# A change to a kernel

A Trainium2 kernel in Tile for eight cores. Each change is traced through the code before it is run; then its result is given, and at the end why.

## The inputs

From the reference program:

~~~python
kernel_name = 'mk_cond_resid_d1_seqx_r2_855ae6'
def setup_float32(seed: int=0):
    np.random.seed(seed)
    _w = jnp.asarray
    def _rec_inputs():
        import jax
        import jax.numpy as jnp
        _rk = jax.random.key(0)
        x = -0.000125 + 0.9999 * jax.random.normal(jax.random.fold_in(_rk, 1), (8, 512, 1024), jnp.float32)
        _lenS = 512 - jax.random.randint(jax.random.fold_in(_rk, 7), (8,), 0, max(1, 512 // 4) + 1, jnp.int32)
        _lenS2 = 512 - jax.random.randint(jax.random.fold_in(_rk, 8), (8,), 0, max(1, 512 // 4) + 1, jnp.int32)
        cond_2048 = 7.82532e-05 + 0.0100527 * jax.random.normal(jax.random.fold_in(_rk, 11), (8, 1024), jnp.float32)
        return (x, cond_2048)
    x, cond_2048 = _rec_inputs()
    def _L0_cond_setup():
        import jax, jax.numpy as jnp
        import numpy as np
        NUM_BLOCKS = 8
        NUM_LAYERS = 4
        EPS = 1e-06
        key = jax.random.key(0)
        ks = jax.random.split(key, 6)
        B, S, H = (4, 2048, 1024)
        inputs = jax.random.normal(ks[0], (B, S, H), dtype=jnp.float32)
        query_vectors = jax.random.normal(ks[1], (NUM_LAYERS, H), dtype=jnp.float32) * 0.01
        lim = float(np.sqrt(6.0 / (H + H)))
        Wk = jax.random.uniform(ks[2], (H, H), minval=-lim, maxval=lim, dtype=jnp.float32)
        Wo = jax.random.uniform(ks[3], (H, H), minval=-lim, maxval=lim, dtype=jnp.float32)
        rms_weight = jnp.ones((H,), dtype=jnp.float32)
        ln_gamma = jnp.ones((H,), dtype=jnp.float32)
        ln_beta = jnp.zeros((H,), dtype=jnp.float32)
        return {'inputs': inputs, 'layer_idx': 1, 'rms_weight': rms_weight, 'query_vectors': query_vectors, 'Wk': Wk, 'Wo': Wo, 'ln_gamma': ln_gamma, 'ln_beta': ln_beta}
    _L0_cond_all = _L0_cond_setup()
    _L0_cond_in = {k: v for k, v in _L0_cond_all.items() if k in ('rms_weight', 'Wk', 'Wo', 'ln_gamma', 'ln_beta')}
    del _L0_cond_all
    return {'x': x, 'cond_2048': cond_2048, 'L0_cond_rms_weight': _L0_cond_in['rms_weight'], 'L0_cond_Wk': _L0_cond_in['Wk'], 'L0_cond_Wo': _L0_cond_in['Wo'], 'L0_cond_ln_gamma': _L0_cond_in['ln_gamma'], 'L0_cond_ln_beta': _L0_cond_in['ln_beta']}
def setup_inputs():
    return {k: jnp.asarray(v).astype(jnp.bfloat16) for k, v in setup_float32(0).items()}
~~~

## The kernel

This version passes the check below.

~~~python
import concourse.bass as bass
from concourse import mybir
from concourse.libnrt import PhysicalAddress, get_dma_mask_from_physical, logical_to_physical_core_id
BF = mybir.dt.bfloat16
F32 = mybir.dt.float32
ALU = mybir.AluOpType
ACTF = mybir.ActivationFunctionType
AX = mybir.AxisListType
ET = mybir.EngineType
H8 = ("core_a", "core_b", "hbm")
WAVES = [(0, 1), (1, 3)]
def input_shard_spec():
    return {
        "x": ("core_a", ("core_b", "hbm"), None),
        "L0_cond_Wk": (H8, None),
        "L0_cond_Wo": (H8, None),
        "L0_cond_rms_weight": (H8,),
        "cond_2048": (None, H8),
    }
def _phys(arm, rank):
    base = arm.logical - arm.logical % 8
    return logical_to_physical_core_id(base + rank, arm.node_id_4, trn_type="TRN2")
def _mask(arm, src, dst):
    return get_dma_mask_from_physical(_phys(arm, src), _phys(arm, dst))
def _count(arm, ranks):
    return sum(bin(_mask(arm, k, 0)).count("1") for k in ranks)
def kernel(tc, ins, outs):
    nc = tc.nc
    x, out = ins["x"], outs[0]
    G8 = [list(range(8))]
    V, S, T_, P, Y = nc.vector, nc.scalar, nc.tensor, nc.gpsimd, nc.sync
    with tc.sbuf_pool(name="sb", bufs=1) as sb, \
         tc.psum_pool(name="ps", bufs=1) as ps, \
         tc.manual_schedule(engines={ET.PE, ET.DVE, ET.Activation, ET.Pool, ET.SP}):
        NW = len(WAVES)
        NT = [nt for _, nt in WAVES]
        MM = [16 * nt for nt in NT]
        OO = [8 * nt for nt in NT]
        xt = [sb.tile([128, 1024], BF, name=f"xt{t}") for t in range(4)]
        wk = sb.tile([128, 1024], BF, name="wk")
        wo = sb.tile([128, 1024], BF, name="wo")
        qv = sb.tile([128, 1], BF, name="qv")
        rw = sb.tile([128, 1], BF, name="rw")
        gm = sb.tile([128, 1024], BF, name="gm")
        be = sb.tile([128, 1024], BF, name="be")
        gs = sb.tile([48, 128], BF, name="gs")
        rall = [sb.tile([128, 8, 8, 2 * NT[w]], BF, name=f"rall{w}") for w in range(NW)]
        wall = sb.tile([128, 8, 8], F32, name="wall")
        stall = [sb.tile([8, 2 * MM[w]], F32, name=f"stall{w}") for w in range(NW)]
        pall = [sb.tile([MM[w], 8, 256], BF, name=f"pall{w}") for w in range(NW)]
        buf = [sb.tile([128, 7, 1024], BF, name=f"buf{t}") for t in range(4)]
        zer = sb.tile([128, 512], BF, name="zer")
        ind = sb.tile([128, 2], BF, name="ind")
        ident = sb.tile([128, 128], BF, name="ident")
        onesf = sb.tile([128, 1], F32, name="onesf")
        mean1 = sb.tile([128, 1], BF, name="mean1")
        ones8 = sb.tile([8, 128], F32, name="ones8")
        half = sb.tile([48, 128], BF, name="half")
        epsf = sb.tile([128, 1], F32, name="epsf")
        gamma, beta = ins["L0_cond_ln_gamma"], ins["L0_cond_ln_beta"]
        H0, H1, HA = slice(0, 512), slice(512, 1024), slice(0, 1024)
        V.memset(zer[:], 0.0)
        ppid = P.partition_id()
        tpid = T_.partition_id()
        def ldx(t):
            Y.dma_start(out=xt[t][:], in_=x[t, :, :])
        def ldrow(dst, vec, hs=HA):
            Y.dma_start(out=dst[:, hs], in_=vec[hs].partition_broadcast(128))
        SEND0 = 8
        shared = [t[:] for t in rall + stall + pall + buf + [wall]]
        with tc.collective(replica_groups=G8, shared_outs=shared, sems=SEND0 + 1 + 4 * 8) as cc:
            Y.dma_start(out=xt[0][:, H0], in_=x[0, :, H0])
            S.dma_start(out=xt[0][:, H1], in_=x[0, :, H1])
            Y.dma_start(out=wk[:, H0], in_=ins["L0_cond_Wk"][:, H0])
            S.dma_start(out=wk[:, H1], in_=ins["L0_cond_Wk"][:, H1])
            Y.dma_start(out=wo[:], in_=ins["L0_cond_Wo"][:, :])
            ldrow(gm, gamma)
            S.preload_act_table_set("natural_log_exp_and_others")
            Y.dma_start(out=qv[:], in_=ins["cond_2048"][1:2, :].rearrange("a p -> p a"))
            Y.dma_start(out=rw[:], in_=ins["L0_cond_rms_weight"][:].rearrange("(p a) -> p a", a=1))
            pid = Y.partition_id()
            Y.dma_start(out=gs[:], in_=gamma[bass.ds(pid * 128, 128)].partition_broadcast(48))
            V.memset(ind[:], 0.0)
            V.memset(ind[0:64, 0:1], 1.0)
            V.memset(ind[64:128, 1:2], 1.0)
            V.memset(onesf[:], 1.0)
            V.memset(mean1[:], -1.0 / 1024)
            V.memset(epsf[:], 1e-6)
            V.memset(ones8[:], 1.0)
            V.memset(half[:], 0.5)
            P.memset(ident[:], 0.0)
            P.affine_select(out=ident[:], in_=ident[:], pattern=[[-1, 128]], base=0, channel_multiplier=1,
                            compare_op=ALU.not_equal, fill=1.0)
            icat = [sb.tile([MM[w], MM[w] + OO[w]], BF, name=f"icat{w}") for w in range(NW)]
            io = [icat[w][:, MM[w]:] for w in range(NW)]
            def consts(w):
                m, O = MM[w], OO[w]
                P.tensor_copy(icat[w][:, 0:m], ident[0:m, 0:m])
                P.tensor_scalar(icat[w][:, m:m + O], ident[0:m, bass.ds((ppid // 4) * O, O)], 2.0, None, ALU.mult)
            nbank = [0]
            def psum(bank, shape=(128, 512), dt=F32):
                nbank[0] += 1
                return ps.tile(list(shape), dt, name=f"ps{nbank[0]}", offset=2048 * bank)
            Yh = [None] * 4
            def newY(t):
                Yh[t] = [psum(2 * (t % 2))[:], psum(2 * (t % 2) + 1)[:]]
            rsb = [sb.tile([128, 8, 2 * NT[w]], BF, name=f"rs{w}") for w in range(NW)]
            xc = [sb.tile([128, 1024], BF, name=f"xc{t}") for t in range(4)]
            xg = [sb.tile([128, 1024], BF, name=f"xg{t}") for t in range(4)]
            xb = [sb.tile([128, 1024], BF, name=f"xb{t}") for t in range(4)]
            xT = [sb.tile([128, 8, 128], BF, name=f"xT{t}") for t in range(4)]
            o = [sb.tile([128, 1024], BF, name=f"o{t}") for t in range(4)]
            rsum = sb.tile([128, 4], F32, name="rsum")
            xx = sb.tile([128, 4], F32, name="xx")
            rstd = sb.tile([128, 4], F32, name="rstd")
            junk = sb.tile([128, 1024], BF, name="junk")
            junka = sb.tile([128, 1024], BF, name="junka")
            W = [dict() for _ in WAVES]
            wkT = sb.tile([128, 8, 128], BF, name="wkT")
            woT = sb.tile([128, 8, 129], BF, name="woT")
            wos = sb.tile([128, 8], F32, name="wos")
            wq = sb.tile([128, 1], F32, name="wq")
            def warm(n, pt):
                for _ in range(n):
                    T_.matmul(pt[:], lhsT=zer[:, 0:128], rhs=zer[:], start=True, stop=True)
            def bsum(w, i, pt, cs=range(8)):
                t0, nt = WAVES[w]
                v = pt[:, 0:16 * nt].rearrange("p (c f) -> p c f", c=8)
                for c in cs:
                    T_.matmul(v[:, c, 2 * i:2 * i + 2], lhsT=xt[t0 + i][:, 128 * c:128 * c + 128], rhs=ind[:],
                              start=True, stop=True)
            def rsend(w, pt):
                V.tensor_copy(rsb[w][:].rearrange("p c f -> p (c f)"), pt[:, 0:16 * NT[w]])
                xchg(w, rall[w][:].rearrange("p r c f -> p r (c f)"), rsb[w][:].rearrange("p c f -> p (c f)"),
                     "R p f -> S p R f")
            def prep_sum(t):
                if t < 3:
                    V.tensor_scalar(junk[:], xt[t][:], -1.0 / 1024, 0.0, ALU.mult, ALU.add, accum_out=rsum[:, t:t + 1])
                else:
                    S.activation(junka[:], xt[t][:], ACTF.Identity, scale=-1.0 / 1024, accum_out=rsum[:, t:t + 1])
            def xtrans(t, bank, eng):
                tx = psum(bank, (128, 8, 128), BF)
                wtrans(xc[t], tx)
                eng(xT[t][:], tx[:])
            def gram(t, bank):
                gp = psum(bank)
                for c in range(8):
                    T_.matmul(gp[:, 0:128], lhsT=xT[t][:, c, :], rhs=xT[t][:, c, :], start=(c == 0), stop=(c == 7))
                return gp
            def gdiag(t, gp):
                jd = sb.tile([128, 128], BF, name=f"jd{t}")
                V.scalar_tensor_tensor(jd[:], gp[:, 0:128], 1.0, ident[:], ALU.mult, ALU.mult, accum_out=xx[:, t:t + 1])
            bst = sb.tile([128, 2, 6], F32, name="bst")
            bmv = sb.tile([128, 2], F32, name="bmv")
            def prep_bn():
                V.bn_aggr(bmv[:], bst[:])
                V.tensor_scalar(rsum[:, 0:1], bmv[:, 0:1], -1.0, None, ALU.mult)
                V.tensor_scalar(xx[:, 0:1], bmv[:, 1:2], 1024.0, None, ALU.mult)
            def prep_c(t):
                V.tensor_scalar(xc[t][:], xt[t][:], rsum[:, t:t + 1], None, ALU.add)
            def prep_g(t):
                V.tensor_tensor(out=xg[t][:], in0=xc[t][:], in1=gm[:], op=ALU.mult)
            def prep_b(t, hs=HA):
                V.tensor_tensor(out=xb[t][:, hs], in0=xt[t][:, hs], in1=be[:, hs], op=ALU.add)
            nx = [0]
            def xchg(k, dst, src, pat):
                inc = cc.remote_dma_broadcast_einops(dst, src, remote_sem=cc.sems[k], repeat=pat,
                                                     local_sem=cc.sems[6])
                cc.wait_inc(cc.sems[k], inc, acquire=[dst])
                nx[0] += 1
            def wtrans(src, tp, cs=range(8)):
                for c in cs:
                    T_.transpose(tp[:, c, :], src[:, 128 * c:128 * c + 128], ident[:])
            def wsums(sp):
                for c in range(8):
                    T_.matmul(sp[:, c:c + 1], lhsT=wo[:, 128 * c:128 * c + 128], rhs=mean1[:], start=True, stop=True)
            def wsend(sp):
                V.tensor_copy(wos[:], sp[:, 0:8])
                xchg(7, wall[:], wos[:], "R p f -> S p R f")
            def wsumred():
                V.tensor_reduce(out=wsm[:], in_=wall[:].rearrange("p r c -> p c r"), axis=AX.X, op=ALU.add)
                V.tensor_copy(woT[:, :, 128], wsm[:])
            wsm = sb.tile([128, 8], F32, name="wsm")
            def kmm(w, bank):
                m = MM[w]
                kp = psum(bank)
                for c in range(8):
                    T_.matmul(kp[:, 0:m], lhsT=wkT[:, c, :], rhs=rall[w][:, :, c, :], start=(c == 0), stop=(c == 7))
                return kp
            def rpack(w):
                m = MM[w]
                rT = sb.tile([128, 8, m], BF, name=f"rT{w}")
                V.tensor_copy(rT[:].rearrange("p c (r f) -> p c r f", r=8), rall[w][:].rearrange("p r c f -> p c r f"))
                W[w]["rT"] = rT
            def ksq(w, kp):
                m = MM[w]
                k = sb.tile([128, m], F32, name=f"k{w}")
                sq = sb.tile([128, m], F32, name=f"sq{w}")
                if w == 0:
                    V.tensor_copy(k[:], kp[:, 0:m])
                    rpack(w)
                    V.tensor_tensor(out=sq[:], in0=k[:], in1=k[:], op=ALU.mult)
                else:
                    S.copy(k[:], kp[:, 0:m])
                return k, sq
            def smm(w, k, sq, bank):
                m = MM[w]
                sp = psum(bank)
                T_.matmul(sp[0:1, m:2 * m], lhsT=wq[:], rhs=k[:], start=True, stop=True)
                T_.matmul(sp[0:1, 0:m], lhsT=onesf[:], rhs=sq[:], start=True, stop=True)
                return sp
            def stcopy(w, sp):
                m = MM[w]
                st = sb.tile([1, 2 * m], F32, name=f"st{w}")
                if w == 0:
                    V.tensor_copy(st[:], sp[0:1, 0:2 * m])
                else:
                    S.copy(st[:], sp[0:1, 0:2 * m])
                xchg(2 + w, stall[w][:], st[:], "R p f -> S (R p) f")
            def pmm(w, bank):
                m = MM[w]
                pp = psum(bank)
                for c in range(8):
                    T_.matmul(pp[0:m, 0:129], lhsT=W[w]["rT"][:, c, :], rhs=woT[:, c, :], start=(c == 0), stop=(c == 7))
                return pp
            def plcopy(w, pp):
                m = MM[w]
                pl = sb.tile([m, 256], BF, name=f"pl{w}")
                V.tensor_scalar(pl[:, 0:128], pp[0:m, 0:128], pp[0:m, 128:129], None, ALU.add)
                V.tensor_tensor(out=pl[:, 128:256], in0=pl[:, 0:128], in1=gs[0:m, :], op=ALU.mult)
                xchg(4 + w, pall[w][:], pl[:], "R p f -> S p R f")
            def scmm(w, bank):
                m, O = MM[w], OO[w]
                sp = psum(bank)
                T_.matmul(sp[:, 0:2 * O].rearrange("p (k f) -> p k f", k=2), lhsT=ones8[:],
                          rhs=stall[w][:].rearrange("p (k f) -> p k f", k=2)[:, :, bass.ds((tpid // 4) * O, O)],
                          start=True, stop=True)
                return sp
            def own(w, ap, i):
                return ap.rearrange("p (q t j) -> p t q j", q=4, t=NT[w])[:, i]
            def softmax(w, sp):
                O, nt = OO[w], NT[w]
                ri = sb.tile([128, O], F32, name=f"ri{w}")
                S.activation(ri[:], sp[:, 0:O], ACTF.Ln, scale=1.0 / 1024, bias=epsf[:])
                S.activation(ri[:], ri[:], ACTF.Exp, scale=-0.5)
                s = sb.tile([128, nt, 8], F32, name=f"s{w}")
                V.tensor_tensor(out=s[:].rearrange("p t (q j) -> p q t j", q=4),
                                in0=sp[:, O:2 * O].rearrange("p (q t j) -> p q t j", q=4, t=nt),
                                in1=ri[:].rearrange("p (q t j) -> p q t j", q=4, t=nt), op=ALU.mult)
                nm = sb.tile([128, nt], F32, name=f"nm{w}")
                V.tensor_reduce(out=nm[:], in_=s[:], axis=AX.X, op=ALU.max, negate=True)
                W[w].update(s=s, nm=nm, e=[None] * nt, rc=[None] * nt, A=[None] * nt)
            def soft(w, i, gap=lambda: None):
                m, t = MM[w], WAVES[w][0] + i
                e = sb.tile([128, 8], F32, name=f"e{t}")
                es = sb.tile([128, 1], F32, name=f"es{t}")
                S.activation(e[:], W[w]["s"][:, i, :], ACTF.Exp, bias=W[w]["nm"][:, i:i + 1], accum_out=es[:])
                gap()
                t1 = sb.tile([m, 8], F32, name=f"tm{t}")
                aw = sb.tile([m, 1], F32, name=f"aw{t}")
                V.scalar_tensor_tensor(t1[:].rearrange("p (q j) -> p q j", q=4), e[0:m, :].rearrange("p (q j) -> p q j", q=4),
                                       1.0, own(w, io[w], i), ALU.mult, ALU.mult, accum_out=aw[:])
                rc = sb.tile([128, 1], F32, name=f"rc{t}")
                V.reciprocal(rc[:], es[:])
                A = sb.tile([m, 128], BF, name=f"A{t}")
                V.tensor_scalar(A[:], half[0:m, :], aw[:], rc[0:m, :], ALU.mult, ALU.mult)
                W[w]["e"][i], W[w]["rc"][i], W[w]["A"][i] = e, rc, A
            def ptrans(w, banks):
                m, O = MM[w], OO[w]
                n = 8 // len(banks)
                PT = sb.tile([128, 8, m + O], BF, name=f"PT{w}")
                for i, b in enumerate(banks):
                    pt = psum(b)
                    v = pt[:, 0:n * (m + O)].rearrange("p (c f) -> p c f", c=n)
                    for c in range(n):
                        T_.matmul(v[:, c, :], lhsT=pall[w][:, n * i + c, 0:128], rhs=icat[w][:], start=True, stop=True)
                    S.copy(PT[:, n * i:n * i + n, :], v)
                W[w]["PT"] = PT
            def gmm(w, bank):
                m, O = MM[w], OO[w]
                gp = psum(bank)
                PT = W[w]["PT"]
                for c in range(8):
                    T_.matmul(gp[0:m, 0:O], lhsT=PT[:, c, 0:m], rhs=PT[:, c, m:m + O], start=(c == 0), stop=(c == 7))
                G = sb.tile([m, O], BF, name=f"G{w}")
                S.activation(G[:], gp[0:m, 0:O], ACTF.Copy, scale=0.5)
                W[w]["G"] = G
            def dmm(w, i, bank):
                m, O = MM[w], OO[w]
                PT, t = W[w]["PT"], WAVES[w][0] + i
                dp = psum(bank)
                for c in range(8):
                    T_.matmul(dp[:, 0:8].rearrange("p (q j) -> p q j", q=4), lhsT=xT[t][:, c, :],
                              rhs=own(w, PT[:, c, m:m + O], i), start=(c == 0), stop=False)
                return dp
            def agmm(w, i, dp):
                T_.matmul(dp[:, 0:8].rearrange("p (q j) -> p q j", q=4), lhsT=W[w]["A"][i][:],
                          rhs=own(w, W[w]["G"][:], i), start=False, stop=True)
            def rstds(w, i, dp):
                t = WAVES[w][0] + i
                tt = slice(t, t + 1)
                e, rc = W[w]["e"][i], W[w]["rc"][i]
                v1 = sb.tile([128, 1], F32, name=f"v1{t}")
                v2 = sb.tile([128, 1], F32, name=f"v2{t}")
                jk = sb.tile([128, 8], F32, name=f"jk{t}")
                V.scalar_tensor_tensor(jk[:], dp[:, 0:8], rc[:], e[:], ALU.mult, ALU.mult,
                                       accum_out=v1[:])
                V.tensor_scalar(v2[:], v1[:], xx[:, tt], 0.0, ALU.add, ALU.max)
                S.activation(rstd[:, tt], v2[:], ACTF.Ln, scale=1.0 / 1024, bias=epsf[:])
                S.activation(rstd[:, tt], rstd[:, tt], ACTF.Exp, scale=-0.5)
            def pre(t, reps=1):
                for k in range(reps):
                    for h in range(2):
                        T_.matmul(Yh[t][h], lhsT=ident[:], rhs=xg[t][:, 512 * h:512 * h + 512], start=True,
                                  stop=(k < reps - 1))
            def addp(w, t):
                At = W[w]["A"][t - WAVES[w][0]][:]
                for h in range(2):
                    T_.matmul(Yh[t][h], lhsT=At, rhs=pall[w][:, 4 * h:4 * h + 4, 128:256], start=False, stop=True)
            def final(t):
                rv = rstd[:, t:t + 1]
                V.scalar_tensor_tensor(o[t][:, H0], Yh[t][0], rv, xb[t][:, H0], ALU.mult, ALU.add)
                yh = sb.tile([128, 512], BF, name=f"yh{t}")
                S.activation(yh[:], Yh[t][1], ACTF.Identity, scale=rv)
                V.tensor_tensor(out=o[t][:, H1], in0=yh[:], in1=xb[t][:, H1], op=ALU.add)
            def sem(t, r):
                return cc.sems[SEND0 + 8 * t + r]
            def pieces(t, r):
                return ((H0, sem(t, 1)), (H1, cc.sems[SEND0 + 32])) if r == 1 and t == 0 else ((HA, sem(t, r)),)
            def send(t):
                for arm in tc.SwitchCoreId([ET.Pool], n=256):
                    r = arm.logical % 8
                    if r == 0:
                        continue
                    pa = PhysicalAddress.from_phys(_phys(arm, 0), node_id=arm.node_id_4)
                    for hs, sm_ in pieces(t, r):
                        cc.remote_dma(buf[t][:, r - 1, hs], o[t][:, hs], remote_sem=sm_, pid=pa.pnc,
                                      routing_id=pa.rid, dma_engine_mask=_mask(arm, r, 0), local_sem=sem(t, 0))
            def arrive(t):
                for arm in tc.SwitchCoreId([ET.Pool], n=256):
                    if arm.logical % 8 == 0:
                        for k in range(1, 8):
                            for hs, sm_ in pieces(t, k):
                                cc.wait_inc(sm_, _count(arm, [k]), acquire=[buf[t][:, k - 1, hs]])
            def sent():
                for arm in tc.SwitchCoreId([ET.Pool], n=256):
                    r = arm.logical % 8
                    if r != 0:
                        for t in range(4):
                            cc.wait_inc(sem(t, 0), len(pieces(t, r)) * _count(arm, [r]),
                                        acquire_for_writing=[o[t][:]], block_collective=True)
            def rows(t, r):
                return out[4 * (r // 4) + t, 128 * (r % 4):128 * (r % 4) + 128, :]
            def store(t):
                for arm in tc.SwitchCoreId([ET.SP], n=256):
                    if arm.logical % 8 != 0:
                        continue
                    for hs in (H0, H1):
                        Y.dma_start(out=rows(t, 0)[:, hs], in_=o[t][:, hs])
                    for r in (1, 2, 4, 5, 6, 3, 7):
                        for hs in ((H0, H1) if r == 1 and t == 0 else (HA,)):
                            Y.dma_start(out=rows(t, r)[:, hs], in_=buf[t][:, r - 1, hs])
            wp = psum(6)
            warm(2, wp)
            bp = psum(5)
            bsum(0, 0, bp, range(4))
            V.bn_stats(bst[:, 0, :], xt[0][:, H0])
            warm(1, wp)
            bsum(0, 0, bp, range(4, 8))
            rsend(0, bp)
            V.memset(xt[1][0:1, 0:1], 0.0)
            ldx(1)
            V.bn_stats(bst[:, 1, :], xt[0][:, H1])
            warm(1, wp)
            tka, tkb = psum(4, (128, 8, 128), BF), psum(7, (128, 8, 128), BF)
            wtrans(wk, tka, range(4))
            S.copy(wkT[:, 0:4, :], tka[:, 0:4, :])
            wtrans(wk, tkb, range(4, 8))
            V.tensor_copy(wkT[:, 4:8, :], tkb[:, 4:8, :])
            V.memset(xt[2][0:1, 0:1], 0.0)
            ldx(2)
            ws = psum(6)
            wsums(ws)
            wsend(ws)
            prep_bn()
            V.tensor_tensor(out=wq[:], in0=qv[:], in1=rw[:], op=ALU.mult)
            kp = kmm(0, 5)
            k, sq = ksq(0, kp)
            V.memset(xt[3][0:1, 0:1], 0.0)
            ldx(3)
            ta, tb = psum(4, (128, 8, 128), BF), psum(7, (128, 8, 128), BF)
            wtrans(wo, ta, range(4))
            S.copy(woT[:, 0:4, 0:128], ta[:, 0:4, :])
            wtrans(wo, tb, range(4, 8))
            V.tensor_copy(woT[:, 4:8, 0:128], tb[:, 4:8, :])
            sp = smm(0, k, sq, 6)
            stcopy(0, sp)
            consts(0)
            wsumred()
            prep_c(0)
            prep_g(0)
            tx = psum(4, (128, 8, 128), BF)
            wtrans(xt[0], tx)
            S.copy(xT[0][:], tx[:])
            pp = pmm(0, 5)
            plcopy(0, pp)
            V.memset(be[0:1, 0:1], 0.0)
            ldrow(be, beta)
            sc = scmm(0, 6)
            b1 = psum(4)
            for i in range(2):
                bsum(1, i, b1)
            newY(0)
            pre(0)
            bsum(1, 2, b1)
            softmax(0, sc)
            soft(0, 0)
            rsend(1, b1)
            ptrans(0, (7,))
            gmm(0, 5)
            dp = dmm(0, 0, 6)
            agmm(0, 0, dp)
            addp(0, 0)
            prep_sum(1)
            prep_c(1)
            rstds(0, 0, dp)
            consts(1)
            rpack(1)
            prep_b(0)
            kp = kmm(1, 5)
            k, sq = ksq(1, kp)
            S.activation(sq[:], k[:], ACTF.Square)
            tx1 = psum(4, (128, 8, 128), BF)
            wtrans(xc[1], tx1)
            final(0)
            sp = smm(1, k, sq, 7)
            stcopy(1, sp)
            send(0)
            pp = pmm(1, 6)
            S.copy(xT[1][:], tx1[:])
            plcopy(1, pp)
            arrive(0)
            store(0)
            prep_g(1)
            warm(1, psum(2))
            sc = scmm(1, 7)
            softmax(1, sc)
            gr = gram(1, 5)
            soft(1, 0, lambda: gdiag(1, gr))
            prep_sum(2)
            prep_c(2)
            ptrans(1, (4, 6))
            newY(1)
            pre(1)
            gmm(1, 7)
            dp = dmm(1, 0, 5)
            agmm(1, 0, dp)
            addp(1, 1)
            rstds(1, 0, dp)
            prep_b(1)
            for t in range(1, 4):
                if t < 3:
                    tx = psum(4, (128, 8, 128), BF)
                    wtrans(xc[t + 1], tx)
                final(t)
                send(t)
                arrive(t)
                store(t)
                if t < 3:
                    soft(1, t)
                    S.copy(xT[t + 1][:], tx[:])
                    prep_g(t + 1)
                    gr = gram(t + 1, 6)
                    if t == 1:
                        prep_sum(3)
                    prep_b(t + 1)
                    dp = dmm(1, t, 5 + 2 * (t % 2))
                    agmm(1, t, dp)
                    gdiag(t + 1, gr)
                    rstds(1, t, dp)
                    newY(t + 1)
                    pre(t + 1)
                    addp(1, t + 1)
                    if t == 1:
                        prep_c(3)
            sent()
            cc.wait_inc(cc.sems[6], nx[0] * P.remote_dma_broadcast_local_sem_inc,
                        acquire_for_writing=[rsb[0][:], rsb[1][:]], block_collective=True)
~~~

## The check

Each version is built for the chip and then run in the instruction-level simulator with its race detector on. The run must end, and the outputs must be finite and agree with the reference within bounds. A version can fail by a data race, a semaphore race, a deadlock, NaN or inf, wrong values, a read of memory that it has not written, or a refusal by the build. The simulator fills memory that was never written with NaN and refuses most reads of bytes that still belong to an earlier tile. Tile gives a tile its slot at its first write; tiles of one tag take their slots in the order in which the code first writes them, while other ready work may be reordered; a deadlock over slots is found when the kernel is built.

## Change 1, to the kernel above

~~~diff
--- before.py
+++ after.py
@@ -47,7 +47,8 @@
         rall = [sb.tile([128, 8, 8, 2 * NT[w]], BF, name=f"rall{w}") for w in range(NW)]
         wall = sb.tile([128, 8, 8], F32, name="wall")
         stall = [sb.tile([8, 2 * MM[w]], F32, name=f"stall{w}") for w in range(NW)]
-        pall = [sb.tile([MM[w], 8, 256], BF, name=f"pall{w}") for w in range(NW)]
+        pall = [sb.tile([MM[w], 8, 128], BF, name=f"pall{w}") for w in range(NW)]
+        ptall = [sb.tile([128, 8, MM[w]], BF, name=f"ptall{w}") for w in range(NW)]
         buf = [sb.tile([128, 7, 1024], BF, name=f"buf{t}") for t in range(4)]
         zer = sb.tile([128, 512], BF, name="zer")
         ind = sb.tile([128, 2], BF, name="ind")
@@ -55,7 +56,7 @@
         onesf = sb.tile([128, 1], F32, name="onesf")
         mean1 = sb.tile([128, 1], BF, name="mean1")
         ones8 = sb.tile([8, 128], F32, name="ones8")
-        half = sb.tile([48, 128], BF, name="half")
+        ones = sb.tile([48, 128], BF, name="ones")
         epsf = sb.tile([128, 1], F32, name="epsf")
         gamma, beta = ins["L0_cond_ln_gamma"], ins["L0_cond_ln_beta"]
         H0, H1, HA = slice(0, 512), slice(512, 1024), slice(0, 1024)
@@ -66,8 +67,8 @@
             Y.dma_start(out=xt[t][:], in_=x[t, :, :])
         def ldrow(dst, vec, hs=HA):
             Y.dma_start(out=dst[:, hs], in_=vec[hs].partition_broadcast(128))
-        SEND0 = 8
-        shared = [t[:] for t in rall + stall + pall + buf + [wall]]
+        SEND0 = 10
+        shared = [t[:] for t in rall + stall + pall + ptall + buf + [wall]]
         with tc.collective(replica_groups=G8, shared_outs=shared, sems=SEND0 + 1 + 4 * 8) as cc:
             Y.dma_start(out=xt[0][:, H0], in_=x[0, :, H0])
             S.dma_start(out=xt[0][:, H1], in_=x[0, :, H1])
@@ -78,8 +79,6 @@
             S.preload_act_table_set("natural_log_exp_and_others")
             Y.dma_start(out=qv[:], in_=ins["cond_2048"][1:2, :].rearrange("a p -> p a"))
             Y.dma_start(out=rw[:], in_=ins["L0_cond_rms_weight"][:].rearrange("(p a) -> p a", a=1))
-            pid = Y.partition_id()
-            Y.dma_start(out=gs[:], in_=gamma[bass.ds(pid * 128, 128)].partition_broadcast(48))
             V.memset(ind[:], 0.0)
             V.memset(ind[0:64, 0:1], 1.0)
             V.memset(ind[64:128, 1:2], 1.0)
@@ -87,16 +86,14 @@
             V.memset(mean1[:], -1.0 / 1024)
             V.memset(epsf[:], 1e-6)
             V.memset(ones8[:], 1.0)
-            V.memset(half[:], 0.5)
+            V.memset(ones[:], 1.0)
             P.memset(ident[:], 0.0)
             P.affine_select(out=ident[:], in_=ident[:], pattern=[[-1, 128]], base=0, channel_multiplier=1,
                             compare_op=ALU.not_equal, fill=1.0)
-            icat = [sb.tile([MM[w], MM[w] + OO[w]], BF, name=f"icat{w}") for w in range(NW)]
-            io = [icat[w][:, MM[w]:] for w in range(NW)]
+            io = [sb.tile([MM[w], OO[w]], BF, name=f"io{w}") for w in range(NW)]
             def consts(w):
                 m, O = MM[w], OO[w]
-                P.tensor_copy(icat[w][:, 0:m], ident[0:m, 0:m])
-                P.tensor_scalar(icat[w][:, m:m + O], ident[0:m, bass.ds((ppid // 4) * O, O)], 2.0, None, ALU.mult)
+                P.tensor_copy(io[w][:], ident[0:m, bass.ds((ppid // 4) * O, O)])
             nbank = [0]
             def psum(bank, shape=(128, 512), dt=F32):
                 nbank[0] += 1
@@ -134,14 +131,12 @@
                 xchg(w, rall[w][:].rearrange("p r c f -> p r (c f)"), rsb[w][:].rearrange("p c f -> p (c f)"),
                      "R p f -> S p R f")
             def prep_sum(t):
-                if t < 3:
+                if t == 2:
                     V.tensor_scalar(junk[:], xt[t][:], -1.0 / 1024, 0.0, ALU.mult, ALU.add, accum_out=rsum[:, t:t + 1])
                 else:
                     S.activation(junka[:], xt[t][:], ACTF.Identity, scale=-1.0 / 1024, accum_out=rsum[:, t:t + 1])
-            def xtrans(t, bank, eng):
-                tx = psum(bank, (128, 8, 128), BF)
-                wtrans(xc[t], tx)
-                eng(xT[t][:], tx[:])
+            def xtcopy(t, tx):
+                S.activation(xT[t][:], tx[:], ACTF.Copy, scale=2.0)
             def gram(t, bank):
                 gp = psum(bank)
                 for c in range(8):
@@ -149,7 +144,7 @@
                 return gp
             def gdiag(t, gp):
                 jd = sb.tile([128, 128], BF, name=f"jd{t}")
-                V.scalar_tensor_tensor(jd[:], gp[:, 0:128], 1.0, ident[:], ALU.mult, ALU.mult, accum_out=xx[:, t:t + 1])
+                V.scalar_tensor_tensor(jd[:], gp[:, 0:128], 0.25, ident[:], ALU.mult, ALU.mult, accum_out=xx[:, t:t + 1])
             bst = sb.tile([128, 2, 6], F32, name="bst")
             bmv = sb.tile([128, 2], F32, name="bmv")
             def prep_bn():
@@ -178,9 +173,7 @@
                 V.tensor_copy(wos[:], sp[:, 0:8])
                 xchg(7, wall[:], wos[:], "R p f -> S p R f")
             def wsumred():
-                V.tensor_reduce(out=wsm[:], in_=wall[:].rearrange("p r c -> p c r"), axis=AX.X, op=ALU.add)
-                V.tensor_copy(woT[:, :, 128], wsm[:])
-            wsm = sb.tile([128, 8], F32, name="wsm")
+                V.tensor_reduce(out=woT[:, :, 128], in_=wall[:].rearrange("p r c -> p c r"), axis=AX.X, op=ALU.add)
             def kmm(w, bank):
                 m = MM[w]
                 kp = psum(bank)
@@ -225,10 +218,24 @@
                 return pp
             def plcopy(w, pp):
                 m = MM[w]
-                pl = sb.tile([m, 256], BF, name=f"pl{w}")
-                V.tensor_scalar(pl[:, 0:128], pp[0:m, 0:128], pp[0:m, 128:129], None, ALU.add)
-                V.tensor_tensor(out=pl[:, 128:256], in0=pl[:, 0:128], in1=gs[0:m, :], op=ALU.mult)
+                pl = sb.tile([m, 128], BF, name=f"pl{w}")
+                V.scalar_tensor_tensor(pl[:], pp[0:m, 0:128], pp[0:m, 128:129], gs[0:m, :], ALU.add, ALU.mult)
                 xchg(4 + w, pall[w][:], pl[:], "R p f -> S p R f")
+            def ptmm(w, bank):
+                m = MM[w]
+                pp = psum(bank)
+                for c in range(8):
+                    for i, l in enumerate((woT[:, c, 0:128], woT[:, c, 128:129].broadcast_to([128, 128]))):
+                        T_.matmul(pp[:, 0:m], lhsT=l, rhs=rall[w][:, :, c, :], start=(c == 0 and i == 0),
+                                  stop=(c == 7 and i == 1))
+                return pp
+            def ptcopy(w, pp, eng):
+                m = MM[w]
+                pt = sb.tile([128, m], BF, name=f"pt{w}")
+                eng(pt[:], pp[:, 0:m])
+                xchg(8 + w, ptall[w][:], pt[:], "R p f -> S p R f")
+            def ptown(w, c):
+                return ptall[w][:, c, bass.ds((tpid // 4) * OO[w], OO[w])]
             def scmm(w, bank):
                 m, O = MM[w], OO[w]
                 sp = psum(bank)
@@ -259,39 +266,26 @@
                 t1 = sb.tile([m, 8], F32, name=f"tm{t}")
                 aw = sb.tile([m, 1], F32, name=f"aw{t}")
                 V.scalar_tensor_tensor(t1[:].rearrange("p (q j) -> p q j", q=4), e[0:m, :].rearrange("p (q j) -> p q j", q=4),
-                                       1.0, own(w, io[w], i), ALU.mult, ALU.mult, accum_out=aw[:])
+                                       1.0, own(w, io[w][:], i), ALU.mult, ALU.mult, accum_out=aw[:])
                 rc = sb.tile([128, 1], F32, name=f"rc{t}")
                 V.reciprocal(rc[:], es[:])
                 A = sb.tile([m, 128], BF, name=f"A{t}")
-                V.tensor_scalar(A[:], half[0:m, :], aw[:], rc[0:m, :], ALU.mult, ALU.mult)
+                V.tensor_scalar(A[:], ones[0:m, :], aw[:], rc[0:m, :], ALU.mult, ALU.mult)
                 W[w]["e"][i], W[w]["rc"][i], W[w]["A"][i] = e, rc, A
-            def ptrans(w, banks):
-                m, O = MM[w], OO[w]
-                n = 8 // len(banks)
-                PT = sb.tile([128, 8, m + O], BF, name=f"PT{w}")
-                for i, b in enumerate(banks):
-                    pt = psum(b)
-                    v = pt[:, 0:n * (m + O)].rearrange("p (c f) -> p c f", c=n)
-                    for c in range(n):
-                        T_.matmul(v[:, c, :], lhsT=pall[w][:, n * i + c, 0:128], rhs=icat[w][:], start=True, stop=True)
-                    S.copy(PT[:, n * i:n * i + n, :], v)
-                W[w]["PT"] = PT
             def gmm(w, bank):
                 m, O = MM[w], OO[w]
                 gp = psum(bank)
-                PT = W[w]["PT"]
-                for c in range(8):
-                    T_.matmul(gp[0:m, 0:O], lhsT=PT[:, c, 0:m], rhs=PT[:, c, m:m + O], start=(c == 0), stop=(c == 7))
+                for c in range(8):
+                    T_.matmul(gp[0:m, 0:O], lhsT=ptall[w][:, c, :], rhs=ptown(w, c), start=(c == 0), stop=(c == 7))
                 G = sb.tile([m, O], BF, name=f"G{w}")
-                S.activation(G[:], gp[0:m, 0:O], ACTF.Copy, scale=0.5)
+                S.copy(G[:], gp[0:m, 0:O])
                 W[w]["G"] = G
             def dmm(w, i, bank):
-                m, O = MM[w], OO[w]
-                PT, t = W[w]["PT"], WAVES[w][0] + i
+                t = WAVES[w][0] + i
                 dp = psum(bank)
                 for c in range(8):
                     T_.matmul(dp[:, 0:8].rearrange("p (q j) -> p q j", q=4), lhsT=xT[t][:, c, :],
-                              rhs=own(w, PT[:, c, m:m + O], i), start=(c == 0), stop=False)
+                              rhs=own(w, ptown(w, c), i), start=(c == 0), stop=False)
                 return dp
             def agmm(w, i, dp):
                 T_.matmul(dp[:, 0:8].rearrange("p (q j) -> p q j", q=4), lhsT=W[w]["A"][i][:],
@@ -316,7 +310,7 @@
             def addp(w, t):
                 At = W[w]["A"][t - WAVES[w][0]][:]
                 for h in range(2):
-                    T_.matmul(Yh[t][h], lhsT=At, rhs=pall[w][:, 4 * h:4 * h + 4, 128:256], start=False, stop=True)
+                    T_.matmul(Yh[t][h], lhsT=At, rhs=pall[w][:, 4 * h:4 * h + 4, :], start=False, stop=True)
             def final(t):
                 rv = rstd[:, t:t + 1]
                 V.scalar_tensor_tensor(o[t][:, H0], Yh[t][0], rv, xb[t][:, H0], ALU.mult, ALU.add)
@@ -370,6 +364,7 @@
             rsend(0, bp)
             V.memset(xt[1][0:1, 0:1], 0.0)
             ldx(1)
+            ldx(2)
             V.bn_stats(bst[:, 1, :], xt[0][:, H1])
             warm(1, wp)
             tka, tkb = psum(4, (128, 8, 128), BF), psum(7, (128, 8, 128), BF)
@@ -377,8 +372,8 @@
             S.copy(wkT[:, 0:4, :], tka[:, 0:4, :])
             wtrans(wk, tkb, range(4, 8))
             V.tensor_copy(wkT[:, 4:8, :], tkb[:, 4:8, :])
-            V.memset(xt[2][0:1, 0:1], 0.0)
-            ldx(2)
+            V.memset(xt[3][0:1, 0:1], 0.0)
+            ldx(3)
             ws = psum(6)
             wsums(ws)
             wsend(ws)
@@ -386,8 +381,6 @@
             V.tensor_tensor(out=wq[:], in0=qv[:], in1=rw[:], op=ALU.mult)
             kp = kmm(0, 5)
             k, sq = ksq(0, kp)
-            V.memset(xt[3][0:1, 0:1], 0.0)
-            ldx(3)
             ta, tb = psum(4, (128, 8, 128), BF), psum(7, (128, 8, 128), BF)
             wtrans(wo, ta, range(4))
             S.copy(woT[:, 0:4, 0:128], ta[:, 0:4, :])
@@ -395,65 +388,68 @@
             V.tensor_copy(woT[:, 4:8, 0:128], tb[:, 4:8, :])
             sp = smm(0, k, sq, 6)
             stcopy(0, sp)
+            V.memset(be[0:1, 0:1], 0.0)
+            ldrow(be, beta)
+            P.tensor_copy(gs[:], gm[0:48, bass.ds(ppid * 128, 128)])
             consts(0)
-            wsumred()
-            prep_c(0)
-            prep_g(0)
             tx = psum(4, (128, 8, 128), BF)
             wtrans(xt[0], tx)
-            S.copy(xT[0][:], tx[:])
-            pp = pmm(0, 5)
-            plcopy(0, pp)
-            V.memset(be[0:1, 0:1], 0.0)
-            ldrow(be, beta)
+            xtcopy(0, tx)
+            prep_c(0)
+            wsumred()
+            prep_g(0)
+            pt = ptmm(0, 5)
+            ptcopy(0, pt, V.tensor_copy)
             sc = scmm(0, 6)
             b1 = psum(4)
-            for i in range(2):
+            for i in range(3):
                 bsum(1, i, b1)
+            pp = pmm(0, 7)
+            softmax(0, sc)
+            def gap():
+                rsend(1, b1)
+                plcopy(0, pp)
+            soft(0, 0, gap)
+            consts(1)
+            gmm(0, 5)
+            dp = dmm(0, 0, 6)
             newY(0)
             pre(0)
-            bsum(1, 2, b1)
-            softmax(0, sc)
-            soft(0, 0)
-            rsend(1, b1)
-            ptrans(0, (7,))
-            gmm(0, 5)
-            dp = dmm(0, 0, 6)
             agmm(0, 0, dp)
             addp(0, 0)
             prep_sum(1)
+            rpack(1)
+            prep_b(0, H0)
+            rstds(0, 0, dp)
+            prep_b(0, H1)
             prep_c(1)
-            rstds(0, 0, dp)
-            consts(1)
-            rpack(1)
-            prep_b(0)
             kp = kmm(1, 5)
             k, sq = ksq(1, kp)
             S.activation(sq[:], k[:], ACTF.Square)
-            tx1 = psum(4, (128, 8, 128), BF)
-            wtrans(xc[1], tx1)
+            pt = ptmm(1, 6)
+            ptcopy(1, pt, S.copy)
             final(0)
             sp = smm(1, k, sq, 7)
             stcopy(1, sp)
+            tx1 = psum(4, (128, 8, 128), BF)
+            wtrans(xc[1], tx1)
             send(0)
             pp = pmm(1, 6)
-            S.copy(xT[1][:], tx1[:])
+            xtcopy(1, tx1)
             plcopy(1, pp)
             arrive(0)
             store(0)
             prep_g(1)
-            warm(1, psum(2))
             sc = scmm(1, 7)
             softmax(1, sc)
             gr = gram(1, 5)
+            gmm(1, 4)
             soft(1, 0, lambda: gdiag(1, gr))
             prep_sum(2)
             prep_c(2)
-            ptrans(1, (4, 6))
+            dp = dmm(1, 0, 5)
             newY(1)
             pre(1)
-            gmm(1, 7)
-            dp = dmm(1, 0, 5)
             agmm(1, 0, dp)
             addp(1, 1)
             rstds(1, 0, dp)
@@ -468,7 +464,7 @@
                 store(t)
                 if t < 3:
                     soft(1, t)
-                    S.copy(xT[t + 1][:], tx[:])
+                    xtcopy(t + 1, tx)
                     prep_g(t + 1)
                     gr = gram(t + 1, 6)
                     if t == 1:
~~~

### Trace

1. The hunks, in order.
- `pall` shrinks from 256 to 128 columns. New `ptall[w]` is `[128, 8, MM[w]]` BF.
- `half` becomes `ones`.
- `SEND0` goes from 8 to 10, and `ptall` joins `shared`.
- The DMA into `gs` is removed; its `pid` goes too.
- `icat` becomes `io[w]`, `[MM, OO]`, written by Pool.
- `prep_sum` runs on Vector only for t == 2. `xtcopy` scales by 2.0, and `gdiag` by 0.25.
- `wsumred` reduces directly into `woT[:, :, 128]`; `wsm` is gone.
- `plcopy` is one instruction. `ptmm`, `ptcopy` and `ptown` are new.
- `ptrans` is removed; `gmm` and `dmm` read `ptall`; `addp` slices the smaller `pall`.
- Main sequence: `ldx(2)`, `ldx(3)` and the load of `be` move; `gs` is copied from `gm`; banks 4 to 7 are reassigned; `warm(1, psum(2))` is dropped.

2. Semaphores. Is there an index collision? Exchanges use 0,1 (rs), 2,3 (st), 4,5 (pl), 6 (local), 7 (wall), 8,9 (ptall). `sem(t, r)` starts at 10+0+0 = 10 and ends at 10+24+7 = 41; `sems[SEND0 + 32]` is 42. The pool has 10+1+32 = 43, so 42 is the last legal index. `nx` counts 2+1+2+2+2 = 9 broadcasts, and the last wait multiplies by `nx[0]`, so it follows the two extra ones.

3. `gs`. Before: a DMA of `gamma[pid*128 : +128]` to 48 partitions. Now: `P.tensor_copy(gs[:], gm[0:48, bass.ds(ppid * 128, 128)])`. `gm` is written by `ldrow(gm, gamma)` early. The maximum column is 7·128+128 = 1024, inside the row. Both operands are SBUF, legal for Pool. The reader is `plcopy`, later in program order for w = 0 and 1, so the write precedes the first read.

4. Scale factors. Old: `io` held 2·identity and `half` 0.5, so A = aw·rc. New: 1·1, the same A. Old `dmm`: x times 2P; new: 2x times P through `scale=2.0`. Old G: P·2P·0.5; new: P·P with a plain copy. `gdiag` takes the diagonal of (2xc)(2xc)ᵀ times 0.25. `xT[0]` is only used in `dmm`, since `xx[0]` comes from `prep_bn`. All agree.

5. Does `ptmm` give the transpose of what `pmm` and `plcopy` produced? For each c it adds `woT[:, c, 0:128]ᵀ @ rall` and the 129th column broadcast to 128 columns, times the same `rall`. Every row of the second term equals the mean term that `plcopy` adds from `pp[0:m, 128:129]`. That is 16 matmuls, start at (0,0), stop at (7,1), one bank. The moving operand has the shape `kmm` uses, `[128, 8, 2nt]`. A zero column step lies within the -1,023 to 1,024 range that the Trainium skill's TensorE page states for fast weight load.

6. `ptall` layout. "R p f -> S p R f" gives `[p, source, column]`; the source core holds output features 128R to 128R+127, and `dmm` pairs `xT[t][:, c, :]` with `ptown(w, c)`. Column order is (rank, t, j); a half of four ranks starts at `(tpid // 4) * O`, O = 8 or 24, and ends at 16 or 48 at most. `own` splits it into q=4, t, j=2: `[128, 4, 2]`, matching the output. Shape and meaning agree.

7. `plcopy`: in0 PSUM, scalar pointer PSUM, in1 `gs` in SBUF. The Trainium skill's PSUM page allows one tensor input from PSUM and does not count pointer scalars. Legal.

8. Banks. Could one be rewritten before its reader in program order?
- 4: tx copied by `xtcopy(0)`, then b1, read by `rsend(1)` in the gap, then tx1, copied, then `gmm(1, 4)`, copied to G, then the loop's tx.
- 5: pt, read by `ptcopy(0)`, `gmm(0)`, kp of wave 1, `gr` read inside `gap`, then `dmm(1,0)`.
- 6: sc read by `softmax(0)`, dp read by `rstds`, pt of wave 1 read by `S.copy`, then pp.
- 7: tb, pp of wave 0 read by `plcopy(0)`, sp, sc, then the loop's dp at t = 1.
Each reader is written before the next writer, so Tile has an edge to build. The `dp` group stays open across `pre(0)`, but `pre` writes banks 0 and 1, so its start flag clears nothing in bank 6.

9. Is there a cycle through Pool? After `stcopy(0)` come `gs`, `io[0]`, then exchanges ptall0, rall1, pall0, then `io[1]`. ptall0 needs `wall`, exchanged earlier. rall1's copy needs `b1`, and pall0's copy needs `pp` and `gs`; neither needs `io[1]`. `softmax(0)` needs `stall0`, exchanged earlier. `rpack(1)` follows the rall1 exchange. No wait points backwards.

10. Moved loads. `ldx(2)` loses its preceding memset, which wrote one element only; the DMA writes all of `xt[2]`. `be` is loaded before `prep_b(0, H0)`, and both halves come before `final(0)`. `rsum[:, 1:2]` is now written on Scalar, and `prep_c(1)` comes after it.

11. `wsumred`. Before: `V.tensor_reduce(out=wsm[:], ..., op=ALU.add)` with `wsm` F32, then `V.tensor_copy(woT[:, :, 128], wsm[:])`. Now `out=woT[:, :, 128]`, and `woT` is `sb.tile([128, 8, 129], BF, ...)`. Is this a legal accumulation? The shapes are fine, 8 outputs from `[128, 8, 8]` F32, and the values would be sound, since compute is FP32 internally. But it is now an add reduction whose output is bfloat16. The stated build refusals include low-precision accumulation. Every other summing output here (`rsum`, `xx`, `aw`, `es`, `v1`) is F32, and the only other `tensor_reduce`, a max, writes F32 too. No line opens an exception around this one. The Trainium skill does not say what such a check accepts, but this operand is exactly its subject.

12. Space: `pall` falls by 4 KiB, `icat` and `PT` shrink or go, `ptall` adds 256+768 bytes. Growth is negative.

13. Weighing. Synchronisation, banks, scales and layouts close. The one open place is the bfloat16 add reduction, where the removed F32 tile and copy are what such a check would require. It would be met while the kernel is built, before any run. The forecast is a refusal by the build; should the check accept it, the version should pass.

Verdict before the run: the build refuses it (chance of passing: 36 in 100).

### Result

The version was refused by the build.

~~~text
ValueError: Not accumulating in float32! This might be a precision bug. Fix or silence `with nc.allow_low_precision(reason=...):`
~~~

## Trying a fix

Step 11 already found this fault: `V.tensor_reduce(out=woT[:, :, 128], ..., op=ALU.add)` gives an add reduction a BF output, which is what "Not accumulating in float32!" names. The repair supplies the F32 tile `wsm` and the cast by `V.tensor_copy`; the other summing outputs are already F32.

~~~diff
--- before.py
+++ after.py
@@ -174,5 +174,7 @@
                 xchg(7, wall[:], wos[:], "R p f -> S p R f")
             def wsumred():
-                V.tensor_reduce(out=woT[:, :, 128], in_=wall[:].rearrange("p r c -> p c r"), axis=AX.X, op=ALU.add)
+                V.tensor_reduce(out=wsm[:], in_=wall[:].rearrange("p r c -> p c r"), axis=AX.X, op=ALU.add)
+                V.tensor_copy(woT[:, :, 128], wsm[:])
+            wsm = sb.tile([128, 8], F32, name="wsm")
             def kmm(w, bank):
                 m = MM[w]
~~~

The reduction now ends in F32 and a plain copy casts it, as in the version that passed, so the message cannot return from this line. The tile costs 32 bytes per partition, far below what `pall` released. What remains is whatever the early refusal hid: the zero-step weights of `ptmm`, the dynamic slices of `ptall`, and the longer-lived banks 4 to 7. The trace found them sound, but none has run yet. Chance of passing: 77 in 100.

The patched version passed the check.

The run confirms that with `wsm` back the build accepts the kernel and the check passes; it was not run on a chip. The patch cures the fault: the add ends in F32 and a copy rounds it. It meets the builder's rule; no run showed a wrong value from the direct write. It gives up one part of the change, the direct write into `woT`, and adds one Vector instruction. The printed code shows no other place to mend. No hunk was tested alone.

## Why change 1 failed

The message and the patch that passed give the rule: outside `nc.allow_low_precision(reason=...)`, the builder refuses this add reduction while its output is bfloat16 and accepts it with a float32 output. It looks at the output's dtype, although `wall` is F32 and the Trainium skill's VectorE page gives FP32 internal compute, so the eight terms should have been summed in F32 and rounded once. Before the change, the F32 `wsm` protected these lines.

On a chip. The build refuses this version, so no program exists and nothing reaches a chip.

The trace in hindsight. The trace's forecast of a refusal was right, by the right cause, and step 11 decided it. One sentence of step 11 is not borne out by the page: the check as printed names "a refusal by the build" and does not list low-precision accumulation among the refusals. Step 11 assumed such a check; the message settles that it exists. The trace named no second fault. These recounts hold: top semaphore index 42 of 43, nine broadcasts, `ptall` 256 + 768 bytes, `ptown` ending at 16 or 48. The patched version keeps everything else of the change, so the check met no failure in the places closed by steps 2 to 10 and 12.

To carry over. When a change drops an F32 temporary and lets an add reduction write straight into a bfloat16 tile, check the output's dtype against the builder's float32-accumulation check, even where the sum itself is sound. The message allows two answers: accumulate into F32, or state the reason in `nc.allow_low_precision(reason=...)` where the lower precision is meant.
